# A change to a kernel

A Trainium2 kernel in raw Bass. Each change is traced through the code before it is run; then its result is given, and at the end why.

## The inputs

The reference program's inputs, by name, type and shape:

~~~text
L0_attn_h_t: float32 [16, 512, 256]
L0_attn_W_DQ: float32 [256, 32]
L0_attn_b_DQ: float32 [32]
L0_attn_W_UQ: float32 [32, 1024]
L0_attn_b_UQ: float32 [1024]
L0_attn_W_DKV: float32 [256, 32]
L0_attn_b_DKV: float32 [32]
L0_attn_W_UK: float32 [32, 1024]
L0_attn_b_UK: float32 [1024]
L0_attn_W_UV: float32 [32, 1024]
L0_attn_b_UV: float32 [1024]
L0_attn_W_QR: float32 [32, 256]
L0_attn_b_QR: float32 [256]
L0_attn_W_KR: float32 [256, 32]
L0_attn_b_KR: float32 [32]
L0_attn_W_O: float32 [1024, 256]
L0_attn_b_O: float32 [256]
L0_ffn_W1: float32 [1024, 256]
L0_ffn_b1: float32 [1024]
L0_ffn_W2: float32 [256, 1024]
L0_ffn_b2: float32 [256]
~~~

## The kernel

This version passes the check below. Parts that the changes do not touch are left out, as marked.

~~~python
from contextlib import ExitStack
import concourse.bass as bass
from concourse import mybir
F32 = mybir.dt.float32
F32R = mybir.dt.float32r
ALU = mybir.AluOpType
ACT = mybir.ActivationFunctionType
# ... lines 8 to 19 stand in the diff
        self.par = parity if self.full else s % 2
        live = lambda b: self.full or 0 <= b < nb
        self.ln, self.qk, self.sm, self.out, self.ffn = (live(s + d) for d in ((2, 1, 0, -1, -2)))
    def has_a(self, task):
        return self.sm if task == "R1" else self.qk
    def has_f(self, task):
        return self.ffn if task[0] in "HY" else self.out
def layer_kernel(nc, x, W_DQ, b_DQ, W_UQ, b_UQ, W_DKV, b_DKV, W_UK, b_UK, W_UV, b_UV, W_QR, b_QR, W_KR, b_KR,
                 W_O, b_O, W1, b1, W2, b2, out):
    NB, S, D = x.shape
    DC = W_DQ.shape[1]
    DR = W_KR.shape[1]
    H = W_QR.shape[1] // DR
    DK = W_UQ.shape[1] // H
    F = W1.shape[0]
    KD = D // P
    NF = F // P
    NT = S // P
    W = DC + DR
    G = 4
    NG = H // G
    KQ = 3 * DC + 2
    SCALE = float(DK + DR) ** -0.5
    MAGIC = 1.5 * 2.0 ** 23
    EPS = 1e-5
    assert (S, D, DC, DR, DK, H) == (512, 256, 32, 32, 128, SLOTS) and NT == SEGS and F == 1024 and NB % 2 == 0
    ctx = ExitStack()
    with ctx:
        def sb(name, shape, dt=F32):
            return ctx.enter_context(nc.sbuf_tensor(name, shape, dt))
        def sem(name):
            return ctx.enter_context(nc.semaphore(name))
        bank = [ctx.enter_context(nc.psum_tensor(n, [P, 512], F32))
                for n in ("bST0", "bST1", "bMX0", "bMX1", "bU", "bL", "bGA", "bGF")]
        ST, MX, U, L, GA, GF = bank[0:2], bank[2:4], bank[4], bank[5], bank[6], bank[7]
        ident = sb("ident", [P, P])
        identr = sb("identr", [P, P], F32R)
# ... lines 57 to 66 stand in the diff
        battn = sb("battn", [P, D])
        b2row = sb("b2row", [P, D])
        b1col = sb("b1col", [P, NF])
        w1T = sb("w1T", [P, KD, F], F32R)
        w2T = sb("w2T", [P, NF, D], F32R)
        xln = sb("xln", [P, NT, D])
        xT = sb("xT", [P, KD, S])
        yln = xT[:, :, :].rearrange("p k s -> p (k s)").rearrange("p (t d) -> p t d", t=NT)
        kf = sb("kf", [P, S])
        cq = sb("cq", [P, S], F32R)
        KA = [sb(f"KA{i}", [P, S], F32R) for i in range(2)]
        KB = [sb(f"KB{i}", [P, S], F32R) for i in range(2)]
        V = [sb(f"V{i}", [P, NT, DC]) for i in range(2)]
        QA = sb("QA", [P, H, S], F32R)
        QB = sb("QB", [W + G, H, S], F32R)
        rowmax = sb("rowmax", [P, H, NT])
        const = [sb(f"const{i}", [P, NT, H]) for i in range(2)]
        mfull = sb("mfull", [P, G, NT])
        shift = sb("shift", [P, NT, W + G], F32R)
        E = sb("E", [P, H, NT, S])
        esum = sb("esum", [P, G, S])
        un = sb("un", [P, NG, S])
        x2 = [sb(f"x2_{i}", [P, NT, D]) for i in range(2)]
        stats = sb("stats", [P, NT, 6])
        mv = sb("mv", [P, 2, NT, 2])
        carrier = sb("carrier", [1, 2])
        vareps = sb("vareps", [P, 2, NT])
        rstd = sb("rstd", [P, 2, NT])
        yh = sb("yh", [P, KD, S], F32R)
        yl = sb("yl", [P, KD, S], F32R)
        hh = sb("hh", [P, NF, S], F32R)
# ... lines 98 to 104 stand in the diff
        wo = Ef[:, 4096:6144].rearrange("p (h n) -> p h n", h=H)
        wuq = Ef[0:DC, 6144:7168]
        wuk = Ef[0:DC, 7168:8192]
        wuv = Ef[0:DC, 8192:9216]
        LQ = Ef[:, 9216:9216 + H * KQ].rearrange("p (h c) -> p h c", h=H)
        RK = Ef[:, 10240:10240 + H * (DC + 1)].rearrange("p (h c) -> p h c", h=H)
        uvT = Ef[:, 10624:10880].rearrange("p (h c) -> p h c", h=H)
# ... lines 112 to 118 stand in the diff
        gsum = Ef[:, 15900:15902]
        gcol = Ef[:, 15902:15904]
# ... lines 121 to 127 stand in the diff
        su_act = sem("su_act")
        row_sent = sem("row_sent")
        x_in = sem("x_in")
        xln_done = sem("xln_done")
        ga_full = sem("ga_full")
# ... lines 133 to 138 stand in the diff
        mx_full = sem("mx_full")
        mx_done = sem("mx_done")
        mf_done = sem("mf_done")
        sh_done = sem("sh_done")
        st_full = sem("st_full")
        e_done = sem("e_done")
        es_done = sem("es_done")
# ... lines 146 to 155 left out
        ve_done = sem("ve_done")
        ve2_done = sem("ve2_done")
        rs_done = sem("rs_done")
        rs2_done = sem("rs2_done")
        yln_done = sem("yln_done")
        x2b_done = sem("x2b_done")
        yh_done = sem("yh_done")
        hh_done = sem("hh_done")
        hl_done = sem("hl_done")
        o_sent = [sem(f"o_sent{i}") for i in range(2)]
        def wait(eng, s, value):
# ... lines 167 to 173 stand in the diff
        def f_index(st, task):
            mine = [t for t in TASKS_F.values() if st.has_f(t)].index(task)
            return mine if not st.full and st.s == 1 else (st.s - 2) * len(TASKS_F) + 4 + mine
        def before(st):
            return Step(st.s - 1, NB, 1 - st.par) if st.full else Step(st.s - 1, NB)
        def f_after_prev(st, task):
            if st.full:
                mine = list(TASKS_F.values()).index(task)
# ... lines 182 to 190 stand in the diff
            for s in range(NB - 2, NB + 2):
                body(Step(s, NB))
# ... lines 193 to 224 stand in the diff
            with nc.allow_non_contiguous_dma(reason="eight numbers"):
                sp.dma_start(AC[KQ - 1:KQ, :].bitcast(F32), alr[KQ - 1:KQ, :, W]).then_inc(row_sent, 16)
            def step(st):
                s = st.s
                if st.out:
                    wait(sp, gf_free, f_after_prev(st, "Y3"))
                    b = s - 1
                    sp.dma_start(x2[1 - st.par][:, :, :],
                                 x[bass.ds(b, 1)].rearrange("a (t p) d -> p (a t) d", p=P)).then_inc(xr_in, 16)
                if st.ln and not (not st.full and s == -2):
                    wait(sp, ga_full, a_index(st, "X1") + 1)
                    sp.dma_start(xln[:, :, :],
                                 x[bass.ds(s + 2, 1)].rearrange("a (t p) d -> p (a t) d", p=P)).then_inc(x_in, 16)
                if st.ffn:
                    for t in range(NT):
                        sp.wait_ge(gf_free, f_index(st, f"Y{t}") + 1)
                        sp.dma_start(out[bass.ds(s - 2, 1), t * P:(t + 1) * P, :].rearrange("a p d -> p (a d)"),
                                     ob[:, t % 2, :]).then_inc(o_sent[t % 2], 16)
            steps(sp, step)
            for i in range(2):
                sp.wait_ge(o_sent[i], 8 * NB * NT + 16)
# ... lines 246 to 253 stand in the diff
            g.affine_select(out=ident[:, :], in_=ident[:, :], compare_op=ALU.not_equal, fill=1.0, base=0,
                            pattern=[[-1, P]], channel_multiplier=1).then_inc(cst, 1)
            g.affine_select(out=headmask[:, :], in_=headmask[:, :], compare_op=ALU.not_equal, fill=1.0, base=-W,
                            pattern=[[-1, G]], channel_multiplier=1).then_inc(cst, 1)
            g.memset(ones32[:, :], 1.0).then_inc(o_sent[0], 16)
            g.memset(neghalf[:, :], -0.5).then_inc(o_sent[1], 16)
            g.memset(ones128, 1.0).then_inc(cst, 1)
            g.memset(shift[:, :, :].bitcast(F32), 0.0).then_inc(cst, 1)
            def shift_group(b, par, gr, prev_full):
                pool.wait_ge(mx_done, b * H * NT + (gr + 1) * G * NT)
                c = const[par][:, :, gr * G:(gr + 1) * G].rearrange("p t h -> p h t")
                g.tensor_tensor(mfull[:, :, :], rowmax[:, gr * G:(gr + 1) * G, :], c, ALU.add).then_inc(mf_done, 1)
                pool.wait_ge(mf_done, b * NG + gr + 1)
                wait(pool, ga_full, prev_full)
                g.tensor_tensor(shift[:, :, W:W + G].rearrange("p t h -> p h t"), c, mfull[:, :, :],
                                ALU.subtract).then_inc(sh_done, 1)
            def step(st):
                s = st.s
                for h in range(SLOTS):
                    if st.out and h == 0:
                        pool.wait_ge(xr_in, s * 16)
                        g.tensor_tensor(x2[1 - st.par][:, :, :], x2[1 - st.par][:, :, :],
                                        battn[:, None, :].broadcast_to([P, NT, D]), ALU.add).then_inc(xb_done, 1)
                    for t in range(SEGS):
                        if st.sm and h == 2 and t == 2:
                            shift_group(s, st.par, 1, a_index(before(st), "R0") + 1)
                        if st.qk and h == 6 and t == 2:
                            wait(pool, ga_free, a_index(st, "S") + 1)
                            shift_group(s + 1, 1 - st.par, 0, a_index(st, "R1") + 1 if st.sm else 0)
# ... lines 283 to 288 left out
                        if st.out and h == 6 and t == 3:
                            pool.wait_ge(yln_done, s)
                            g.tensor_tensor(x2[1 - st.par][:, :, :], x2[1 - st.par][:, :, :],
                                            b2row[:, None, :].broadcast_to([P, NT, D]), ALU.add).then_inc(x2b_done, 1)
                        if st.sm and t >= 1:
                            pool.wait_ge(e_done, s * H * NT + h * NT + t + 1)
                            if t == 1 and h % G == 0:
                                wait(pool, l_full, s * NG + h // G)
                            if t > 1:
                                pool.wait_ge(es_done, s * 3 * H + 3 * h + t - 1)
                            first = E[:, h, 0, :] if t == 1 else esum[:, h % G, :]
                            g.tensor_tensor(esum[:, h % G, :], first, E[:, h, t, :], ALU.add).then_inc(es_done, 1)
                        task = TASKS_F.get((h, t), "")
                        if st.ffn and task.startswith("H"):
                            f = int(task[1])
                            pool.wait_ge(hh_done, (s - 2) * NF + f + 1)
                            g.tensor_tensor(hl[:, f, :], hf, hh[:, f, :], ALU.subtract).then_inc(hl_done, 1)
            steps(pool, step)
# ... lines 307 to 317 stand in the diff
                    for t in range(SEGS):
                        if st.sm:
                            n = s * H * NT + h * NT + t
                            if t == 0:
                                wait(act, pv_full, (s - 1) * NG * NT + (h // G + 1) * NT)
                                wait(act, es_done, (s - 1) * 3 * H + 3 * h + 3)
                            act.wait_ge(st_full, n + 1)
                            a.activation(E[:, h, t, :], ST[t % 2][:, :], ACT.Exp, scale=SCALE).then_inc(e_done, 1)
                        task = TASKS_A.get((h, t), "")
                        if task and st.has_a(task):
                            n = a_index(st, task)
                            act_a_task(st, task, n)
                        task = TASKS_F.get((h, t), "")
                        if task and st.has_f(task):
                            act_f_task(st, task, f_index(st, task))
# ... lines 333 to 348 stand in the diff
                                 ACT.Copy).then_inc(ga_free, 1)
                elif kind == "R":
                    gr = int(task[1])
                    if gr == 1:
                        wait(act, st_full, st.s * H * NT)
                    else:
                        wait(act, st_full, st.s * H * NT + G * NT if st.sm else 0)
                    for j in range(G):
                        last = a.activation(QB[W:W + G, gr * G + j, :], GA[W:W + G, :], ACT.Copy,
                                            scale=headmask[W:W + G, j:j + 1])
                    last.then_inc(ga_free, 1)
                elif kind == "Q":
                    h = int(task[1])
                    act.wait_ge(ga_full, n + 1)
                    if st.sm:
                        wait(act, st_full, st.s * H * NT + (h + 1) * NT)
                        wait(act, mx_full, st.s * H * NT + (h + 1) * NT)
                    a.activation(QA[:, h, :], GA[:, :], ACT.Copy).then_inc(qh_done, 1)
                    a.activation(QB[0:W, h, :], GA[0:W, :], ACT.Copy).then_inc(qh_done, 1)
            def act_f_task(st, task, n):
                kind = task[0]
                if kind == "T":
                    act.wait_ge(gf_full, n + 1)
                    a.activation(yh[:, int(task[1]), :], GF[:, :], ACT.Copy).then_inc(yh_done, 1)
                elif kind == "H":
                    f = int(task[1])
                    act.wait_ge(gf_full, n + 1)
                    if f:
                        act.wait_ge(hl_done, (st.s - 2) * NF + f)
                    if f == 0:
# ... lines 379 to 385 stand in the diff
            done = [0]
# ... lines 387 to 448 stand in the diff
                    last = v.bn_stats(stats[:, t, :], src[:, t, :])
                last.then_inc(made, 1)
                dve.wait_ge(made, b + 1)
                v.memset(carrier[0:1, which:which + 1], 0.0)
                for t in range(NT):
                    last = v.bn_aggr(mv[:, which, t, :], stats[:, t, :])
                last.then_inc(mvd, 1)
                dve.wait_ge(mvd, b + 1)
                v.tensor_scalar(vareps[:, which, :], mv[:, which, :, 1], EPS, None, ALU.add).then_inc(ved, 1)
            def step(st):
                s = st.s
                for h in range(SLOTS):
                    for t in range(SEGS):
                        task = TASKS_A.get((h, t), "")
                        if task and st.has_a(task):
                            dve_a_task(st, task, a_index(st, task))
                        if (h >= 2 and st.qk) or (h < 2 and st.sm):
                            b, head = (s + 1, h - 2) if h >= 2 else (s, h + 6)
                            if t == 0:
                                wait(dve, mf_done, (b - 1) * NG + head // G + 1)
                            dve.wait_ge(mx_full, b * H * NT + head * NT + t + 1)
                            v.reduce_max(rowmax[:, head, t:t + 1], MX[t % 2][:, :], AX.X).then_inc(mx_done, 1)
# ... lines 471 to 473 left out
                        if (h == 2 and st.out) or (h == 6 and st.sm):
                            b, gr = (s - 1, 1) if h == 2 else (s, 0)
                            dve.wait_ge(l_full, b * NG + gr + 1)
                            c = slice(t * P, (t + 1) * P)
                            if t == 0 and gr == 0:
                                wait(dve, gf_full, f_index(st, "O1") + 1 if st.out else 0)
                            if t == 0 and gr == 1 and st.qk:
                                dve.wait_ge(c_done, 2 * (s + 1) + 2)
                            v.reciprocal(un[:, gr, c], L[:, c]).then_inc(rec_done, 1)
                        if (h == 3 and t == 2 and st.out) or (h == 7 and t == 2 and st.sm):
# ... lines 484 to 486 left out
                            v.tensor_tensor(un[:, gr, :], U[:, :], un[:, gr, :], ALU.mult).then_inc(un_done, 1)
                        if st.ln and (h, t) == (4, 1):
                            ln_stats(xln, 0, lambda: dve.wait_ge(x_in, (s + 3) * 16), st_done, mv_done, ve_done, s + 2)
                        if st.ln and (h, t) == (5, 3):
                            dve.wait_ge(rs_done, s + 3)
                            for i in range(NT):
                                last = v.tensor_scalar(xln[:, i, :], xln[:, i, :], mv[:, 0, i, 0:1],
                                                       rstd[:, 0, i:i + 1], ALU.subtract, ALU.mult)
                            last.then_inc(xln_done, 1)
                        if st.out and (h, t) == (5, 1):
                            ln_stats(x2[1 - st.par], 1, lambda: dve.wait_ge(gf_free, f_index(st, "O1") + 1),
                                     st2_done, mv2_done, ve2_done, s - 1)
# ... lines 499 to 505 stand in the diff
                            last.then_inc(yln_done, 1)
            def dve_a_task(st, task, n):
# ... lines 508 to 521 stand in the diff
                elif kind == "S":
                    dve.wait_ge(ga_full, n + 1)
# ... lines 524 to 530 stand in the diff
                kind = task[0]
                if kind == "O":
                    i = int(task[1])
                    dve.wait_ge(gf_full, n + 1)
                    dve.wait_ge(xb_done, st.s)
                    two = x2[1 - st.par][:, 2 * i:2 * i + 2, :].rearrange("p t d -> p (t d)")
                    v.tensor_tensor(two, GF[:, :], two, ALU.add).then_inc(gf_free, 1)
                elif kind == "T":
                    k = int(task[1])
                    dve.wait_ge(yh_done, (st.s - 1) * KD + k + 1)
                    v.tensor_tensor(yl[:, k, :], GF[:, :], yh[:, k, :], ALU.subtract).then_inc(gf_free, 1)
                elif kind == "H":
# ... lines 543 to 545 left out
                elif kind == "Y":
                    i = int(task[1])
                    dve.wait_ge(gf_full, n + 1)
                    if i == 0:
                        dve.wait_ge(x2b_done, st.s - 1)
                    if i == 0:
                        dve.wait_ge(hl_done, (st.s - 1) * NF)
# ... lines 553 to 594 stand in the diff
                    for t in range(SEGS):
                        tok = slice(t * P, (t + 1) * P)
                        if st.sm:
                            n = s * H * NT + h * NT + t
                            if (h, t) == (0, 0):
                                pe.wait_ge(ga_free, a_index(before(st), "R0") + 1)
                            if (h, t) == (G, 0):
                                pe.wait_ge(ga_free, a_index(st, "R1") + 1)
                            wait(pe, e_done, n - 1)
                            mm(ST[t % 2][:, :], KA[st.par][:, tok], QA[:, h, :], start=True, stop=False)
                            mm(ST[t % 2][:, :], KB[st.par][0:W + G, tok], QB[:, h, :], start=False,
                               stop=True).then_inc(st_full, 1)
                        task = TASKS_A.get((h, t), "")
                        if task and st.has_a(task):
                            pe_a_task(st, task, a_index(st, task))
                        if (h >= 2 and st.qk) or (h < 2 and st.sm):
                            b, head, p = (s + 1, h - 2, 1 - st.par) if h >= 2 else (s, h + 6, st.par)
                            if t == 0:
                                src = st if h >= 2 else before(st)
                                pe.wait_ge(ga_free, a_index(src, f"Q{head}") + 1)
                            wait(pe, mx_done, b * H * NT + head * NT + t - 1)
                            mm(MX[t % 2][:, :], QA[:, head, tok], KA[p][:, :], start=True, stop=True).then_inc(mx_full, 1)
# ... lines 617 to 619 left out
                        if t == 1 and ((h < G and st.out) or (h >= G and st.sm)):
                            b, gr, p = (s - 1, 1, 1 - st.par) if h < G else (s, 0, st.par)
                            i = h % G
                            if i == 0:
                                pe.wait_ge(e_done, (b * H + (gr + 1) * G) * NT)
                                wait(pe, un_done, b * NG + gr)
                            for j in range(G):
                                r = slice(j * DC, (j + 1) * DC)
                                last = mm(U[r, :], V[p][:, i, :], E[:, gr * G + j, i, :], start=(i == 0),
                                          stop=(i == NT - 1))
                            last.then_inc(pv_full, 1)
                        if t == 2 and ((h == 0 and st.out) or (h == G and st.sm)):
                            b, gr = (s - 1, 1) if h == 0 else (s, 0)
                            pe.wait_ge(es_done, (b * H + (gr + 1) * G) * 3)
                            wait(pe, rec_done, (b * NG + gr) * 4)
                            for j in range(G):
                                r = slice(j * DC, (j + 1) * DC)
                                last = mm(L[r, :], ones32[:, :], esum[:, j, :], start=True, stop=True)
                            last.then_inc(l_full, 1)
            def pe_a_task(st, task, n):
# ... lines 640 to 654 stand in the diff
                    last = mm(GA[:, :], AQ[:, int(task[1]), :, :].rearrange("k a c -> k (a c)"), cq[0:KQ, :], start=True, stop=True)
                elif kind == "S":
                    for t in range(NT):
                        last = mm(GA[:, t * H:(t + 1) * H], cq[0:KQ, t * P:(t + 1) * P], AC[:, :], start=True, stop=True)
                elif kind == "V":
                    for t in range(NT):
                        last = mm(GA[:, t * DC:(t + 1) * DC], kf[0:DC, t * P:(t + 1) * P], ident[0:DC, 0:DC],
                                  start=True, stop=True)
                elif kind == "R":
                    gr = int(task[1])
                    pe.wait_ge(sh_done, (st.s if gr else b) * NG + gr + 1)
                    for t in range(NT):
                        last = mm(GA[0:W + G, t * P:(t + 1) * P], shift[:, t, :], identr[:, :], start=True, stop=True)
                last.then_inc(ga_full, 1)
            def pe_f_task(st, task, n):
                kind = task[0]
                wait(pe, gf_free, n)
                i = int(task[1])
                if kind == "O":
                    if i == 0:
                        pe.wait_ge(un_done, st.s * NG)
                    for t in range(2):
                        q = slice((2 * i + t) * P, (2 * i + t + 1) * P)
                        for gr in range(NG):
                            last = mm(GF[:, t * D:(t + 1) * D], un[:, gr, q], M[:, gr, :], start=(gr == 0), stop=(gr == NG - 1))
                elif kind == "T":
                    if i == 0:
                        pe.wait_ge(yln_done, st.s)
                    for t in range(NT):
                        last = tr(GF[:, t * P:(t + 1) * P], yln[:, t, i * P:(i + 1) * P], ident[:, :])
                elif kind == "H":
                    f = slice(i * P, (i + 1) * P)
                    for k in range(KD):
                        mm(GF[:, :], w1T[:, k, f], yh[:, k, :], start=(k == 0), stop=False)
                        last = mm(GF[:, :], w1T[:, k, f], yl[:, k, :], start=False, stop=(k == KD - 1))
                elif kind == "Y":
                    q = slice(i * P, (i + 1) * P)
                    if i == 0:
                        pe.wait_ge(hl_done, (st.s - 1) * NF)
                    for f in range(NF):
# ... lines 695 to 701 stand in the diff
        "L0_ffn_W2", "L0_ffn_b2"]
def kernel(**inputs):
    import numpy as _np
    import concourse.bacc as _bacc
    from concourse import mybir as _mybir
    from concourse.bass_utils import run_bass_kernel_spmd as _run
    nc = _bacc.Bacc("TRN2", target_bir_lowering=False, num_devices=1)
    arrays, args = {}, []
    for name in _INS:
        a = _np.ascontiguousarray(inputs[name])
        arrays[f"in_{name}"] = a
        args.append(nc.dram_tensor(f"in_{name}", a.shape, _mybir.dt.from_np(a.dtype), kind="ExternalInput").ap())
    shape = inputs["L0_attn_h_t"].shape
    args.append(nc.dram_tensor("out_0", shape, F32, kind="ExternalOutput").ap())
# ... lines 716 to 718 left out
~~~

## The check

Each version is built for the chip and then run in the instruction-level simulator with its race detector on. The run must end, and the outputs must be finite and agree with the reference within bounds. A version can fail by a data race, a semaphore race, a deadlock, NaN or inf, wrong values, a read of memory that it has not written, or a refusal by the build. The simulator fills memory that was never written with NaN and refuses most reads of bytes that still belong to an earlier tile.

## Change 1, to the kernel above

~~~diff
--- before.py
+++ after.py
@@ -8,12 +8,12 @@
 AX = mybir.AxisListType
 P = 128
 SLOTS, SEGS = 8, 4
-TASKS_A = {(0, 0): "X0", (0, 1): "X1", (0, 2): "K", (0, 3): "C", (1, 1): "Q0", (1, 3): "S", (2, 1): "Q1",
+TASKS_A = {(0, 0): "X0", (0, 1): "X1", (0, 2): "K", (1, 1): "Q0", (1, 3): "S", (2, 1): "Q1",
            (2, 3): "R1", (3, 1): "Q2", (4, 1): "Q3", (5, 1): "Q4", (5, 3): "V", (6, 1): "Q5", (6, 3): "R0",
            (7, 1): "Q6", (7, 3): "Q7"}
 TASKS_F = {(0, 0): "H0", (0, 2): "H1", (1, 0): "H2", (1, 2): "H3", (2, 0): "H4", (2, 2): "H5", (3, 0): "H6",
-           (3, 2): "H7", (4, 0): "O0", (4, 2): "Y0", (5, 0): "O1", (5, 2): "Y1", (6, 1): "T0", (6, 2): "Y2",
-           (7, 1): "T1", (7, 2): "Y3"}
+           (3, 2): "H7", (4, 0): "O0", (4, 1): "O1", (4, 3): "Y0", (5, 2): "Y1", (6, 0): "Y2", (6, 2): "T0",
+           (6, 3): "T1", (7, 2): "Y3"}
 class Step:
     def __init__(self, s, nb, parity=None):
         self.s, self.full = s, parity is not None
@@ -57,10 +57,9 @@
         ones32 = sb("ones32", [P, 32])
         neghalf = sb("neghalf", [P, NT])
         headmask = sb("headmask", [P, G])
-        wk = sb("wk", [P, KD, P])
-        wc = sb("wc", [P, KD, KQ])
+        wk = sb("wk", [P, KD, W + DC])
         bk = sb("bk", [P, 1])
-        bc = sb("bc", [P, 1])
+        bc = sb("bc", [3 * DC, 1])
         AQ = sb("AQ", [KQ, H, 2, W], F32R)
         AC = sb("AC", [KQ, H], F32R)
         M = sb("M", [P, NG, D])
@@ -98,7 +97,7 @@
         hl = sb("hl", [P, NF, S], F32R)
         ob = sb("ob", [P, 2, D])
         hf = ob[:, :, :].rearrange("p a d -> p (a d)")
-        cf = un[0:KQ, 1, :]
+        cf = un[0:3 * DC, 1, :]
         Ef = E[:, :, :, :].rearrange("p h t s -> p (h t s)")
         w1n = Ef[:, 0:2048].rearrange("p (n d) -> p n d", n=NF)
         w2n = Ef[:, 2048:4096].rearrange("p (n f) -> p n f", n=KD)
@@ -112,7 +111,8 @@
         buvb = Ef[:, 11008:12032].rearrange("p (h c) -> p h c", h=H)
         AF = Ef[0:KQ, 12032:12032 + H * (W + 1)].rearrange("p (h c) -> p h c", h=H)
         alr = Ef[0:KQ, 12608:12608 + H * (W + 1)].rearrange("p (h c) -> p h c", h=H)
-        colb = Ef[:, 13200:13200 + 3 * H].rearrange("p (k h) -> p k h", k=3)
+        brow = Ef[0:H, 15910:15910 + 3 * P].rearrange("h (k p) -> h k p", k=3)
+        b1row = Ef[0:H, 13696:13696 + P]
         ones128 = Ef[:, 13312:13440]
         bot = Ef[:, 13440:13696]
         wabs = Ef[:, 13824:15872]
@@ -121,7 +121,6 @@
         grec = Ef[:, 15904:15906]
         w_at = sem("w_at")
         w_ff = sem("w_ff")
-        memz = sem("memz")
         cst = sem("cst")
         su_pe = sem("su_pe")
         su_dve = sem("su_dve")
@@ -133,6 +132,7 @@
         ga_free = sem("ga_free")
         gf_full = sem("gf_full")
         gf_free = sem("gf_free")
+        kf_done = sem("kf_done")
         k_done = sem("k_done")
         c_done = sem("c_done")
         qh_done = sem("qh_done")
@@ -167,7 +167,7 @@
             if isinstance(value, int) and value <= 0:
                 return
             eng.wait_ge(s, value)
-        N_AT = 31
+        N_AT, N_FF = 23, 4
         def a_index(st, task):
             mine = [t for t in TASKS_A.values() if st.has_a(t)].index(task)
             return mine if not st.full and st.s == -1 else st.s * len(TASKS_A) + (len(TASKS_A) - 1) + mine
@@ -182,9 +182,15 @@
                 return (st.s - 3) * len(TASKS_F) + 4 + mine + 1
             p = Step(st.s - 1, NB)
             return f_index(p, task) + 1 if p.has_f(task) else 0
-        def steps(eng, body):
-            for s in range(-2, 2):
-                body(Step(s, NB))
+        def steps(eng, body, attention_weights=None, ffn_weights=None):
+            body(Step(-2, NB))
+            if attention_weights:
+                attention_weights()
+            body(Step(-1, NB))
+            if ffn_weights:
+                ffn_weights()
+            body(Step(0, NB))
+            body(Step(1, NB))
             with eng.Fori(1, NB // 2 - 1) as pair:
                 body(Step(pair * 2, NB, 0))
                 body(Step(pair * 2 + 1, NB, 1))
@@ -193,32 +199,34 @@
         block = ctx.enter_context(nc.Block())
         @block.sync
         def _(sp):
-            def at(dst, src):
-                with nc.allow_non_contiguous_dma(reason="short bias columns, once"):
-                    sp.dma_start(dst, src).then_inc(w_at, 16)
-            sp.wait_ge(memz, 2)
+            def loads(arrived):
+                def at(dst, src):
+                    with nc.allow_non_contiguous_dma(reason="short bias columns, once"):
+                        sp.dma_start(dst, src).then_inc(arrived, 16)
+                return at
+            at = loads(w_at)
             sp.dma_start(xln[:, :, :], x[0].rearrange("(t p) d -> p t d", p=P)).then_inc(x_in, 16)
+            for j, w in enumerate((W_DKV, W_KR, W_DQ)):
+                at(wk[:, :, j * DC:(j + 1) * DC], w.rearrange("(k p) c -> p k c", p=P))
             at(wuq, W_UQ)
             at(wuk, W_UK)
             at(wuv, W_UV)
             for j in range(2):
-                at(wk[:, :, j * W:j * W + DC], W_DKV.rearrange("(k p) c -> p k c", p=P))
-                at(wk[:, :, j * W + DC:(j + 1) * W], W_KR.rearrange("(k p) c -> p k c", p=P))
                 at(bk[j * W:j * W + DC, :], b_DKV.rearrange("(c a) -> c a", a=1))
                 at(bk[j * W + DC:(j + 1) * W, :], b_KR.rearrange("(c a) -> c a", a=1))
             for j in range(3):
-                at(wc[:, :, j * DC:(j + 1) * DC], W_DQ.rearrange("(k p) c -> p k c", p=P))
                 at(bc[j * DC:(j + 1) * DC, :], b_DQ.rearrange("(c a) -> c a", a=1))
                 at(AF[j * DC:(j + 1) * DC, :, DC:W], W_QR.rearrange("c (h r) -> c h r", h=H))
             for j in range(2):
                 at(AF[3 * DC + j:3 * DC + j + 1, :, DC:W], b_QR.rearrange("(a h r) -> a h r", a=1, h=H))
             for j, b in enumerate((b_UQ, b_UK, b_UV)):
-                at(colb[:, j, :], b.rearrange("(h p) -> p h", p=P))
+                at(brow[:, j, :], b.rearrange("(h p) -> h p", p=P))
             at(wo, W_O.rearrange("(h p) n -> p h n", p=P))
             at(bot, b_O.rearrange("(a n) -> a n", a=1).broadcast_to([P, D]))
+            at = loads(w_ff)
             at(w1n, W1.rearrange("(n p) d -> p n d", p=P))
             at(w2n, W2.rearrange("(n p) f -> p n f", p=P))
-            at(b1col[:, :], b1.rearrange("(n p) -> p n", p=P))
+            at(b1row, b1.rearrange("(n p) -> n p", p=P))
             at(b2row[:, :], b2.rearrange("(a n) -> a n", a=1).broadcast_to([P, D]))
             sp.wait_ge(su_dve, 9)
             sp.dma_start(AQ[KQ - 1:KQ, :, 0, :].bitcast(F32), alr[KQ - 1:KQ, :, 0:W]).then_inc(row_sent, 16)
@@ -246,8 +254,6 @@
         @block.gpsimd
         def _(pool):
             g = nc.gpsimd
-            g.memset(wc[:, :, :], 0.0).then_inc(memz, 1)
-            g.memset(bc[:, :], 0.0).then_inc(memz, 1)
             g.memset(ident[:, :], 0.0).then_inc(cst, 1)
             g.memset(headmask[:, :], 0.0).then_inc(cst, 1)
             pool.wait_ge(cst, 2)
@@ -307,11 +313,13 @@
         @block.scalar
         def _(act):
             a = nc.scalar
-            act.wait_ge(w_at, 16 * N_AT)
-            for j in range(2):
-                if j:
-                    act.wait_ge(su_act, 1)
-                a.activation(wabs, Ef[:, 2048 * j:2048 * (j + 1)], ACT.Abs, accum_out=gsum[:, j:j + 1]).then_inc(su_act, 1)
+            def ffn_weights():
+                act.wait_ge(w_ff, 16 * N_FF)
+                for j in range(2):
+                    if j:
+                        act.wait_ge(su_act, 1)
+                    a.activation(wabs, Ef[:, 2048 * j:2048 * (j + 1)], ACT.Abs,
+                                 accum_out=gsum[:, j:j + 1]).then_inc(su_act, 1)
             def step(st):
                 s = st.s
                 for h in range(SLOTS):
@@ -333,16 +341,20 @@
             def act_a_task(st, task, n):
                 kind = task[0]
                 b = st.s + 1
-                if kind in "XKCVR":
+                if kind in "XKVR":
                     act.wait_ge(ga_full, n + 1)
                 if kind == "X":
                     a.activation(xT[:, int(task[1]), :], GA[:, :], ACT.Copy).then_inc(ga_free, 1)
                 elif kind == "K":
                     wait(act, k_done, 2 * b)
-                    a.activation(kf[:, :], GA[:, :], ACT.Identity, bias=bk[:, 0:1]).then_inc(ga_free, 1)
-                elif kind == "C":
+                    for j in range(2):
+                        q = slice(j * W, (j + 1) * W)
+                        a.activation(kf[q, :], GA[0:W, :], ACT.Identity, bias=bk[q, 0:1]).then_inc(kf_done, 1)
                     wait(act, c_done, 2 * b)
-                    a.activation(cf, GA[0:KQ, :], ACT.Identity, bias=bc[0:KQ, 0:1]).then_inc(ga_free, 1)
+                    for j in range(3):
+                        q = slice(j * DC, (j + 1) * DC)
+                        last = a.activation(cf[q, :], GA[W:W + DC, :], ACT.Identity, bias=bc[q, 0:1])
+                    last.then_inc(ga_free, 1)
                 elif kind == "V":
                     wait(act, pv_full, (st.s) * NG * NT)
                     a.activation(V[1 - st.par][:, :, :].rearrange("p t c -> p (t c)"), GA[:, 0:NT * DC],
@@ -379,7 +391,7 @@
                         for i in range(2):
                             act.wait_ge(o_sent[i], 8 * NT * (st.s - 2) + 16)
                     a.activation(hf, GF[:, :], ACT.Relu, bias=b1col[:, f:f + 1]).then_inc(gf_free, 1)
-            steps(act, step)
+            steps(act, step, None, ffn_weights)
         @block.vector
         def _(dve):
             v = nc.vector
@@ -387,62 +399,66 @@
             def su(ins):
                 done[0] += 1
                 ins.then_inc(su_dve, 1)
-            dve.wait_ge(memz, 2)
-            v.memset(bc[3 * DC:3 * DC + 2, :], 1.0)
+            v.memset(cq[3 * DC:KQ, :].bitcast(F32), 1.0)
             for i in range(2):
                 v.memset(KB[i][W:W + G, :].bitcast(F32), 1.0)
-            dve.wait_ge(cst, 6)
-            su(v.tensor_copy(identr[:, :], ident[:, :]))
-            dve.wait_ge(w_at, 16 * N_AT)
-            dve.wait_ge(su_pe, 1)
-            tq = bank[0][:, 0:H * DC].rearrange("p (h c) -> p h c", h=H)
-            tk = bank[0][:, H * DC:2 * H * DC].rearrange("p (h c) -> p h c", h=H)
-            for j in range(3):
-                v.tensor_copy(LQ[:, :, j * DC:(j + 1) * DC], tq)
-            for j in range(2):
-                v.tensor_copy(LQ[:, :, 3 * DC + j], colb[:, 0, :])
-            v.tensor_copy(RK[:, :, 0:DC], tk)
-            v.tensor_copy(RK[:, :, DC], colb[:, 1, :])
-            v.tensor_copy(uvT, bank[1][:, 0:H * DC].rearrange("p (h c) -> p h c", h=H))
-            su(v.tensor_copy(buvb, colb[:, 2, :, None].broadcast_to([P, H, P])))
-            dve.wait_ge(su_pe, 2)
-            ap = bank[2][0:KQ, 0:H * (DC + 1)].rearrange("p (h c) -> p h c", h=H)
-            su(v.tensor_copy(AF[:, :, 0:DC], ap[:, :, 0:DC]))
-            su(v.tensor_copy(AF[:, :, W], ap[:, :, DC]))
-            dve.wait_ge(su_dve, 4)
-            su(v.tensor_copy(AQ[:, :, 0, :], AF[:, :, 0:W]))
-            su(v.tensor_copy(AC[:, :], AF[:, :, W]))
-            dve.wait_ge(su_dve, 6)
-            v.tensor_tensor(alr[:, :, 0:W], AF[:, :, 0:W], AQ[:, :, 0, :], ALU.subtract)
-            su(v.tensor_tensor(alr[:, :, W], AF[:, :, W], AC[:, :], ALU.subtract))
-            dve.wait_ge(su_dve, 7)
-            lo = slice(2 * DC, 3 * DC)
-            su(v.tensor_copy(AQ[lo, :, 0, :], alr[lo, :, 0:W]))
-            su(v.tensor_copy(AC[lo, :], alr[lo, :, W]))
-            dve.wait_ge(su_pe, 3)
-            v.tensor_copy(M[:, 0, :], bank[3][:, 0:D])
-            v.tensor_copy(M[:, 1, :], bank[3][:, D:2 * D])
-            su(v.tensor_tensor(battn[:, :], bank[4][:, 0:D], bot, ALU.add))
-            dve.wait_ge(row_sent, 32)
-            v.tensor_copy(AQ[:, :, 1, :], AQ[:, :, 0, :])
-            dve.wait_ge(su_pe, 4)
-            su(v.tensor_scalar(gcol, bank[5][:, 0:2], 1.0 / (F * D), EPS, ALU.mult, ALU.add))
-            dve.wait_ge(su_dve, 11)
-            su(v.reciprocal(grec, gcol))
-            dve.wait_ge(su_dve, 12)
-            for j in range(2):
-                wj = Ef[:, 2048 * j:2048 * (j + 1)]
-                su(v.tensor_scalar(wj, wj, grec[:, j:j + 1], MAGIC, ALU.mult, ALU.add))
-                dve.wait_ge(su_dve, done[0])
-                su(v.tensor_scalar(wj, wj, -MAGIC, 1.0, ALU.add, ALU.min))
-            assert done[0] == 16
-            for i in range(8):
-                dve.wait_ge(su_pe, 5 + i)
-                if i < 4:
-                    dst = w1T[:, i // 2, (i % 2) * 512:(i % 2 + 1) * 512]
-                else:
-                    dst = w2T[:, 2 * (i - 4):2 * (i - 4) + 2, :].rearrange("p n d -> p (n d)")
-                su(v.tensor_scalar(dst, bank[i][:, :], -1.0, None, ALU.max))
+            def attention_weights():
+                dve.wait_ge(cst, 6)
+                dve.wait_ge(w_at, 16 * N_AT)
+                su(v.tensor_copy(identr[:, :], ident[:, :]))
+                dve.wait_ge(su_pe, 1)
+                tq = bank[0][:, 0:H * DC].rearrange("p (h c) -> p h c", h=H)
+                tk = bank[0][:, H * DC:2 * H * DC].rearrange("p (h c) -> p h c", h=H)
+                tv = bank[1][:, 0:H * DC].rearrange("p (h c) -> p h c", h=H)
+                tb = bank[1][:, H * DC:H * DC + 3 * H].rearrange("p (k h) -> p k h", k=3)
+                for j in range(3):
+                    v.tensor_copy(LQ[:, :, j * DC:(j + 1) * DC], tq)
+                for j in range(2):
+                    v.tensor_copy(LQ[:, :, 3 * DC + j], tb[:, 0, :])
+                v.tensor_copy(RK[:, :, 0:DC], tk)
+                v.tensor_copy(RK[:, :, DC], tb[:, 1, :])
+                v.tensor_copy(uvT, tv)
+                su(v.tensor_copy(buvb, tb[:, 2, :, None].broadcast_to([P, H, P])))
+                dve.wait_ge(su_pe, 2)
+                prod = bank[2][0:KQ, 0:H * (DC + 1)].rearrange("p (h c) -> p h c", h=H)
+                su(v.tensor_copy(AF[:, :, 0:DC], prod[:, :, 0:DC]))
+                su(v.tensor_copy(AF[:, :, W], prod[:, :, DC]))
+                dve.wait_ge(su_dve, 4)
+                su(v.tensor_copy(AQ[:, :, 0, :], AF[:, :, 0:W]))
+                su(v.tensor_copy(AC[:, :], AF[:, :, W]))
+                dve.wait_ge(su_dve, 6)
+                v.tensor_tensor(alr[:, :, 0:W], AF[:, :, 0:W], AQ[:, :, 0, :], ALU.subtract)
+                su(v.tensor_tensor(alr[:, :, W], AF[:, :, W], AC[:, :], ALU.subtract))
+                dve.wait_ge(su_dve, 7)
+                lo = slice(2 * DC, 3 * DC)
+                su(v.tensor_copy(AQ[lo, :, 0, :], alr[lo, :, 0:W]))
+                su(v.tensor_copy(AC[lo, :], alr[lo, :, W]))
+                dve.wait_ge(su_pe, 3)
+                v.tensor_copy(M[:, 0, :], bank[3][:, 0:D])
+                v.tensor_copy(M[:, 1, :], bank[3][:, D:2 * D])
+                su(v.tensor_tensor(battn[:, :], bank[4][:, 0:D], bot, ALU.add))
+                dve.wait_ge(row_sent, 32)
+                su(v.tensor_copy(AQ[:, :, 1, :], AQ[:, :, 0, :]))
+            def ffn_weights():
+                dve.wait_ge(w_ff, 16 * N_FF)
+                dve.wait_ge(su_pe, 4)
+                v.tensor_copy(b1col[:, :], bank[5][:, NF:2 * NF])
+                su(v.tensor_scalar(gcol, bank[5][:, 0:2], 1.0 / (F * D), EPS, ALU.mult, ALU.add))
+                dve.wait_ge(su_dve, 12)
+                su(v.reciprocal(grec, gcol))
+                dve.wait_ge(su_dve, 13)
+                for j in range(2):
+                    wj = Ef[:, 2048 * j:2048 * (j + 1)]
+                    su(v.tensor_scalar(wj, wj, grec[:, j:j + 1], MAGIC, ALU.mult, ALU.add))
+                    dve.wait_ge(su_dve, done[0])
+                    su(v.tensor_scalar(wj, wj, -MAGIC, 1.0, ALU.add, ALU.min))
+                for i in range(8):
+                    dve.wait_ge(su_pe, 5 + i)
+                    if i < 4:
+                        dst = w1T[:, i // 2, (i % 2) * 512:(i % 2 + 1) * 512]
+                    else:
+                        dst = w2T[:, 2 * (i - 4):2 * (i - 4) + 2, :].rearrange("p n d -> p (n d)")
+                    su(v.tensor_scalar(dst, bank[i][:, :], -1.0, None, ALU.max))
             def ln_stats(src, which, ready, made, mvd, ved, b):
                 ready()
                 for t in range(NT):
@@ -499,7 +515,7 @@
                         if st.out and (h, t) == (6, 0):
                             dve.wait_ge(rs2_done, s)
                             if st.qk:
-                                dve.wait_ge(ga_full, a_index(st, "C") + 1)
+                                dve.wait_ge(ga_full, a_index(st, "K") + 1)
                             for i in range(NT):
                                 last = v.tensor_scalar(yln[:, i, :], x2[1 - st.par][:, i, :], mv[:, 1, i, 0:1],
                                                        rstd[:, 1, i:i + 1], ALU.subtract, ALU.mult)
@@ -508,14 +524,13 @@
                 kind = task[0]
                 b, p = st.s + 1, 1 - st.par
                 if kind == "K":
-                    dve.wait_ge(ga_free, n + 1)
+                    dve.wait_ge(kf_done, 2 * b + 2)
                     wait(dve, st_full, (b - 1) * H * NT)
                     v.tensor_copy(KA[p][:, :], kf[:, :]).then_inc(k_done, 1)
                     dve.wait_ge(k_done, 2 * b + 1)
                     v.tensor_tensor(KB[p][0:W, :], kf[0:W, :], KA[p][0:W, :], ALU.subtract).then_inc(k_done, 1)
-                elif kind == "C":
                     dve.wait_ge(ga_free, n + 1)
-                    v.tensor_copy(cq[0:KQ, :], cf).then_inc(c_done, 1)
+                    v.tensor_copy(cq[0:3 * DC, :], cf).then_inc(c_done, 1)
                     dve.wait_ge(c_done, 2 * b + 1)
                     mid = slice(DC, 2 * DC)
                     v.tensor_tensor(cq[mid, :], cf[mid, :], cq[mid, :], ALU.subtract).then_inc(c_done, 1)
@@ -524,7 +539,7 @@
                     v.tensor_copy(const[p][:, :, :].rearrange("p t h -> p (t h)"), GA[:, 0:NT * H]).then_inc(ga_free, 1)
                 elif kind == "Q":
                     h = int(task[1])
-                    dve.wait_ge(qh_done, b * 2 * H + 2 * h + 2)
+                    dve.wait_ge(qh_done, b * 2 * H + 2 * h + 1)
                     v.tensor_tensor(QA[W:2 * W, h, :], GA[W:2 * W, :], QA[W:2 * W, h, :],
                                     ALU.subtract).then_inc(ga_free, 1)
             def dve_f_task(st, task, n):
@@ -553,42 +568,57 @@
                     if i >= 2:
                         dve.wait_ge(o_sent[i % 2], 8 * NT * (st.s - 2) + 32)
                     v.tensor_tensor(ob[:, i % 2, :], GF[:, 0:D], x2[st.par][:, i, :], ALU.add).then_inc(gf_free, 1)
-            steps(dve, step)
+            steps(dve, step, attention_weights, ffn_weights)
         @block.tensor
         def _(pe):
             mm = nc.tensor.matmul
             tr = nc.tensor.transpose
-            pe.wait_ge(cst, 6)
-            pe.wait_ge(w_at, 16 * N_AT)
-            for j, (w, bk_) in enumerate(((wuq, bank[0]), (wuk, bank[0]), (wuv, bank[1]))):
+            def attention_weights():
+                pe.wait_ge(cst, 6)
+                pe.wait_ge(w_at, 16 * N_AT)
+                for j, (w, to) in enumerate(((wuq, bank[0]), (wuk, bank[0]), (wuv, bank[1]))):
+                    for h in range(H):
+                        c = (j % 2) * H * DC + h * DC
+                        tr(to[:, c:c + DC], w[:, h * DK:(h + 1) * DK], ident[0:DC, 0:DC])
+                for j in range(3):
+                    c = H * DC + j * H
+                    last = tr(bank[1][:, c:c + H], brow[:, j, :], ident[0:H, 0:H])
+                last.then_inc(su_pe, 1)
+                pe.wait_ge(su_dve, 2)
                 for h in range(H):
-                    c = (j % 2) * H * DC + h * DC
-                    last = tr(bk_[:, c:c + DC], w[:, h * DK:(h + 1) * DK], ident[0:DC, 0:DC])
-            last.then_inc(su_pe, 1)
-            pe.wait_ge(su_dve, 2)
-            for h in range(H):
-                last = mm(bank[2][0:KQ, h * (DC + 1):(h + 1) * (DC + 1)], LQ[:, h, :], RK[:, h, :], start=True, stop=True)
-            last.then_inc(su_pe, 1)
-            for h in range(H):
-                r = (h % G) * DC
-                mm(bank[3][r:r + DC, (h // G) * D:(h // G + 1) * D], uvT[:, h, :], wo[:, h, :], start=True, stop=True)
-            for h in range(H):
-                last = mm(bank[4][:, 0:D], buvb[:, h, :], wo[:, h, :], start=(h == 0), stop=(h == H - 1))
-            last.then_inc(su_pe, 1)
-            pe.wait_ge(su_act, 2)
-            mm(bank[5][:, 0:2], ones128, gsum, start=True, stop=True).then_inc(su_pe, 1)
-            pe.wait_ge(su_dve, 16)
-            for i in range(8):
-                for j in range(4):
-                    if i < 4:
-                        src = w1n[:, (i % 2) * 4 + j, (i // 2) * P:(i // 2 + 1) * P]
-                    else:
-                        n = 2 * (i - 4) + j // 2
-                        src = w2n[:, j % 2, n * P:(n + 1) * P]
-                    last = tr(bank[i][:, j * P:(j + 1) * P], src, ident[:, :])
+                    last = mm(bank[2][0:KQ, h * (DC + 1):(h + 1) * (DC + 1)], LQ[:, h, :], RK[:, h, :],
+                              start=True, stop=True)
                 last.then_inc(su_pe, 1)
-            pe.wait_ge(su_dve, 24)
-            pe.wait_ge(row_sent, 32)
+                for h in range(H):
+                    r = (h % G) * DC
+                    mm(bank[3][r:r + DC, (h // G) * D:(h // G + 1) * D], uvT[:, h, :], wo[:, h, :],
+                       start=True, stop=True)
+                for h in range(H):
+                    last = mm(bank[4][:, 0:D], buvb[:, h, :], wo[:, h, :], start=(h == 0), stop=(h == H - 1))
+                last.then_inc(su_pe, 1)
+                pe.wait_ge(su_dve, 11)
+            def ffn_weights():
+                pe.wait_ge(w_ff, 16 * N_FF)
+                pe.wait_ge(su_act, 2)
+                mm(bank[5][:, 0:2], ones128, gsum, start=True, stop=True)
+                tr(bank[5][:, NF:2 * NF], b1row, ident[0:NF, 0:NF]).then_inc(su_pe, 1)
+                pe.wait_ge(mx_done, 6 * NT)
+                pe.wait_ge(ga_free, len(TASKS_A) - 1)
+                pe.wait_ge(qh_done, 2 * H)
+                for i in range(8):
+                    if i == 0:
+                        pe.wait_ge(su_dve, 15)
+                    if i == 4:
+                        pe.wait_ge(su_dve, 17)
+                    for j in range(4):
+                        if i < 4:
+                            src = w1n[:, (i % 2) * 4 + j, (i // 2) * P:(i // 2 + 1) * P]
+                        else:
+                            n = 2 * (i - 4) + j // 2
+                            src = w2n[:, j % 2, n * P:(n + 1) * P]
+                        last = tr(bank[i][:, j * P:(j + 1) * P], src, ident[:, :])
+                    last.then_inc(su_pe, 1)
+                pe.wait_ge(su_dve, 25)
             def step(st):
                 s = st.s
                 for h in range(SLOTS):
@@ -640,15 +670,20 @@
                 kind = task[0]
                 b, p = st.s + 1, 1 - st.par
                 wait(pe, ga_free, n)
+                tasks = [t for t in TASKS_A.values() if st.has_a(t)]
+                came = tasks[tasks.index(task) - 1]
+                if task == "X0":
+                    wait(pe, qh_done, b * 2 * H)
+                elif came[0] == "Q":
+                    pe.wait_ge(qh_done, b * 2 * H + 2 * int(came[1]) + 2)
                 if kind == "X":
                     if task == "X0":
                         pe.wait_ge(xln_done, b + 1)
                     for t in range(NT):
                         last = tr(GA[:, t * P:(t + 1) * P], xln[:, t, int(task[1]) * P:(int(task[1]) + 1) * P], ident[:, :])
-                elif kind in "KC":
-                    w = wk if kind == "K" else wc
+                elif kind == "K":
                     for k in range(KD):
-                        last = mm(GA[0:(P if kind == "K" else KQ), :], w[:, k, :], xT[:, k, :], start=(k == 0), stop=(k == KD - 1))
+                        last = mm(GA[0:W + DC, :], wk[:, k, :], xT[:, k, :], start=(k == 0), stop=(k == KD - 1))
                 elif kind == "Q":
                     if task == "Q0":
                         pe.wait_ge(c_done, 2 * b + 2)
@@ -695,7 +730,7 @@
                         mm(GF[:, 0:D], hh[:, f, q], w2T[:, f, :], start=(f == 0), stop=False)
                         last = mm(GF[:, 0:D], hl[:, f, q], w2T[:, f, :], start=False, stop=(f == NF - 1))
                 last.then_inc(gf_full, 1)
-            steps(pe, step)
+            steps(pe, step, attention_weights, ffn_weights)
 _INS = ["L0_attn_h_t", "L0_attn_W_DQ", "L0_attn_b_DQ", "L0_attn_W_UQ", "L0_attn_b_UQ", "L0_attn_W_DKV",
         "L0_attn_b_DKV", "L0_attn_W_UK", "L0_attn_b_UK", "L0_attn_W_UV", "L0_attn_b_UV", "L0_attn_W_QR",
         "L0_attn_b_QR", "L0_attn_W_KR", "L0_attn_b_KR", "L0_attn_W_O", "L0_attn_b_O", "L0_ffn_W1", "L0_ffn_b1",
~~~

### Trace

1. The hunks in order.
- `TASKS_A` loses "C". `TASKS_F` reorders O, Y and T.
- `wk` becomes [P, KD, 96], `wc` goes, `bc` is [96,1], `cf` is `un[0:96,1,:]`.
- `colb` gives way to `brow` and `b1row` in Ef. `memz` goes and `kf_done` comes. `N_AT`=23, `N_FF`=4. `steps` takes two hooks.
- SP splits its loads over `w_at` and `w_ff`. Pool loses two memsets.
- ACT moves the weight sums into a hook, and K also does C's work.
- DVE writes cq's ones once, hooks its setup, and subtracts for Q after one `qh_done`.
- PE hooks its setup and adds `qh_done` waits in `pe_a_task`.

2. DMA counts. The `w_at` loads are 3 (wk) + 3 + 4 (bk) + 6 (bc, AF) + 2 + 3 (brow) + 2 = 23. The `w_ff` loads are w1n, w2n, b1row, b2row = 4. Both match.

3. Ef ranges. `brow` covers 15910..16294 of 16384. `gsum`, `gcol` and `grec` end at 15906. `b1row` covers 13696..13824, between `bot` (ends 13696) and `wabs` (starts 13824). `alr` ends at 13128. No overlap. The SBUF total shrinks with `wc`.

4. `su_dve` by hand: identr 1, buvb 2, AF 3 and 4, AQ 5, AC 6, alr 7, low rows 8 and 9, battn 10, AQ second copy 11, gcol 12, grec 13, w1 14 and 15, w2 16 and 17, eight copies 18..25. The waits are 2, 4, 6, 7, 9 (SP), 11, 12, 13, 15, 17 and 25, each on the value of its producer. `su_pe`: 1, 2, 3, then 4 after the b1 transpose, then 5..12, against DVE's `5 + i`.

5. Does the late setup meet live banks? `attention_weights` uses banks 0..4 after step -2, in which PE does nothing, and ends with `pe.wait_ge(su_dve, 11)`. `ffn_weights` rewrites all eight after step -1. Banks 2 and 3 are covered by `mx_done` 24 (heads 0..5 times 4). GA is covered by `ga_free` 14 (15 tasks less R1) and `qh_done` 16. Bank 5's sum and bias are read before su_dve 12. GF is first used at s=1. Closed.

6. Is E overwritten before w1n and w2n are used? Exp first runs at s=0 after `st_full`, and PE issues that only after su_dve 25. The DVE in-place writes follow su_pe 4, which follows su_act 2. Closed.

7. Engines that lost setup waits. ACT reads `bk` and `bc` in K after `ga_full`, and PE waited for w_at 368 before that. `headmask` follows PE's cst 6 likewise. Pool reads `battn` at s=1 after `xr_in`; SP issues that load after waiting for X1's `ga_full` at s=-1, which follows su_dve 11. `b2row` is read after `yln_done`, behind DVE's w_ff wait. PE's lost `row_sent` wait is covered by su_dve 11, which follows `row_sent` 32.

8. Bias transposes. `tr(bank[1][:, c:c+H], brow[:, j, :], ident[0:H, 0:H])` turns [8,128] into [128,8] at columns 256..280, and `tb` reads the same columns. The wuv transposes occupy 0..256. b1 goes to bank 5 columns 8..16 beside the sums in 0..2. A later start clears bits and not data, as the Trainium skill's PSUM page states, so the sums survive.

9. Task K. The product fills GA[0:96]: DKV, KR, DQ. ACT writes kf[0:64] and kf[64:128] from GA[0:64], and cf in three 32-row parts from GA[64:96]. GA[96:128] is not read by K. Row blocks start at 0, 32 or 64. Input and bias starts differ for some parts; the printed rules name no ScalarE restriction there, and the Trainium skill does not say, so this keeps some build risk.

10. cq rows 96 and 97. `v.memset(cq[3 * DC:KQ, :].bitcast(F32), 1.0)` writes them before any read, and `v.tensor_copy(cq[0:3 * DC, :], cf)` leaves them alone. PE reads them after `c_done` from the same engine. The ones match the two bias rows of AQ and AC.

11. cf aliases un[:,1]. At step s, ACT writes it at (0,2) after K's `ga_full`. PE's O0 and O1 of step s-1 are earlier in PE's order, and matmuls complete in program order. The reciprocal into un[:,1] at (2,0) is later and waits for `c_done` 2(s+1)+2. kf's old readers are covered by `wait(act, k_done, 2 * b)` and by PE's V preceding K. `kf_done` gives 2 at b=0, and DVE waits for 2b+2.

12. Does the Q overlap collide? DVE waits for `qh_done` 2h+1, the full-height QA copy. ACT's QB copy then reads GA partitions 0..63 while DVE reads 64..127. The PSUM page allows different quadrants of one bank at once. DVE's QA rows 64..127 do not meet the QB write. No conflict by bytes or quadrants.

13. Can PE overwrite GA, or read QB, before the QB copy ends? S after Q0 waits for b·16+2; Q2 after Q1 waits for b·16+4 at s=-1, and at s=0 R1 takes that wait. V after Q4 waits for b·16+10. Q7 waits on Q6. X0 at step s waits for (s+1)·16, which is Q7 of the previous step.

14. At s=NB-1 the list is only R1, so `came` is "R1" and no wait is issued. Is Q7's QB copy then free? ACT's exp at (0,0) follows that copy in its strict FIFO; PE's ST at (0,2) waits for `e_done` s·32+1, so GA is safe by R1 at (2,3). Head 7's QB read also follows R1's `ga_free`, an ACT increment after the copy.

15. F order. There are still 16 tasks, with 4 in s=1 (O0, O1, T0, T1), and Y3 is still last, so `f_index` and `f_after_prev` hold. O0 at (4,0) follows the un product at (3,2). DVE's statistics at (5,1) follow O1 at (4,1). `yln` at (6,0) waits for `rs2_done` and K's `ga_full`, the last xT reader now. T0 at (6,2) waits for `yln_done`.

16. Deadlock. Y2 at (6,0) needs `o_sent[0]` for Y0, which SP sends after Y0's `gf_free` at (4,3). ACT's R0 at (6,3) needs Pool's shift at (6,2), whose maxima for heads 0..3 finish at h=5. DVE at (0,2) waits on ACT's K, which needs the exp at (0,2) and PE's K; PE there needs no maximum from DVE's (0,2). No cycle. The `rs_done` and `rs2_done` producers are in omitted, unchanged lines.

17. The counts, aliases and orders all close. The riskiest new access is ACT's QB read of GA beside DVE's read, closed by the partition split, with PE's overwrite held by `pe.wait_ge(qh_done, b * 2 * H + 2 * int(came[1]) + 2)`. What remains is a stricter bank rule in the checker or a refusal over the bias's start partition. The forecast is a pass.

Verdict before the run: it passes the check (chance of passing: 84 in 100).

### Result

The version failed with a data race.

~~~text
RaceCondition: Single-core race (core 0)
READ(neghalf) without proper synchronization with prior op WRITE(neghalf) which is Pool instruction #11, but this READ is only synchronized with Pool instructions through #6.
Prior Instruction I-263 :  PL Memset out=[dt.float32@neghalf_set:[[4, 128], [1, 4]]] mode=Const constant=3204448256  update:S[o_sent1]+=16
Current Instruction I-267 :  PL TensorTensor wait:S[ve_done]>=1 out=[dt.float32@rstd_set:[[8, 128], [1, 4]]] in=[dt.float32@vareps_set:[[8, 128], [1, 4]], dt.float32@neghalf_set:[[4, 128], [1, 4]]] op=AluOpType.pow  update:S[rs_done]++1
~~~

## Trying a fix

The message says that Pool's own `TensorTensor` pow, which waits only for `ve_done` 1, reads `neghalf` with no ordering after Pool's memset of it, instruction #11; the read is covered only through #6. Its own line is left out, likely among 283 to 288. Before the change DVE waited for `cst` 6 ahead of its steps, so the first `ve_done` carried that wait back to Pool. The change moved `dve.wait_ge(cst, 6)` into `attention_weights`, which runs after step -2, while that step's `ln_stats` already raises `ve_done`. Pool's only earlier wait is `cst` 2, after two memsets. A repair must complete `neghalf` before Pool's first pow. A Pool wait for `cst` 6 does this without returning DVE's setup to the front, and covers the `shift` memset too.

~~~diff
--- before.py
+++ after.py
@@ -266,4 +266,5 @@
             g.memset(ones128, 1.0).then_inc(cst, 1)
             g.memset(shift[:, :, :].bitcast(F32), 0.0).then_inc(cst, 1)
+            pool.wait_ge(cst, 6)
             def shift_group(b, par, gr, prev_full):
                 pool.wait_ge(mx_done, b * H * NT + (gr + 1) * G * NT)
~~~

Six Pool instructions raise `cst`, the last being the `shift` memset after `neghalf`; each core works in order, so the wait completes `neghalf` before any pow. Nothing else raises `cst`, and all six increments precede the wait, so it cannot deadlock or count wrongly. No space changes. The run stopped at the first pow, so later parts of the change are untested: the `qh_done` overlap and the split K copies could still hide a fault, though their orders close on recount. Chance of passing: 84 in 100.

The patched version passed the check.

The pass confirms that the missing order on `neghalf` was the race, and that the `qh_done` overlap and split K copies clear the check; the patched version was not run on a chip. The wait cures the fault as the checker counts it and keeps both late setup hooks. It also makes Pool wait for `shift` before its steps, a little more than `neghalf` needs. The place of the `pow` among lines 283 to 288 remains a guess.

## Why change 1 failed

The rule comes from the message: a Pool read needs a synchronized path from the earlier Pool write. On the chip, both operands cover 128 partitions from start 0, so each core reads what it wrote itself. The Trainium skill's GPSIMD page places the hazard between different cores, so this pair is checker only. No chip run shows it.

The trace in hindsight. Step 7, "Engines that lost setup waits", failed. It checked `bk`, `bc`, `headmask`, `battn` and `b2row`, but never `neghalf`, nor what DVE's moved `cst` wait had ordered for other engines. The consumer's lines are left out. Still, `neghalf`'s only increment is on `o_sent[1]`, and the printed wait for `rs_done` s+3 at (5, 3) shows that `rstd` is made inside step -2, before DVE's wait for `cst` 6. PE waits for `cst` 6 in its own hook, but nothing that step -2 waits for comes from PE. That was enough to open the question. Step 17 was therefore wrong to say that the orders all close, and its list of what remained left this one out.

Step 4's list of `su_dve` waits leaves out 14 and 16, which DVE issues as `dve.wait_ge(su_dve, done[0])`; each matches its producer, so its conclusion stands.

Step 14 noticed that R1 alone issues no `qh_done` wait in the last attention step, and closed it through `e_done` s·32+1 and ACT's FIFO order. That argument holds on the printed lines, and the patched version passed with no wait added there.

To carry over. When a setup wait moves behind the first step of a pipeline, list every constant that the wait ordered, including for other engines through chained semaphores. Check each reader in that first step, Pool reading Pool's own memset included.
